# A change to a kernel

A Trainium2 kernel in raw Bass. Each change is traced through the code before it is run; then its result is given, and at the end why.

## The inputs

From the reference program:

~~~python
kernel_name = 'mk_macaron_d1_jaxref_r8_7f8258'
~~~

The reference program's inputs, by name, type and shape:

~~~text
L0_attn_x: float32 [8, 512, 128]
L0_attn_Wq: float32 [128, 1024]
L0_attn_Wk: float32 [128, 1024]
L0_attn_Wv: float32 [128, 1024]
L0_attn_Wo: float32 [1024, 128]
L0_ffn_gate_weight: float32 [32, 128]
L0_ffn_gate_bias: float32 [32]
L0_ffn_w_gate: float32 [32, 128, 64]
L0_ffn_w_up: float32 [32, 128, 64]
L0_ffn_w_down: float32 [32, 64, 128]
L0_ffn_shared_w_gate: float32 [128, 64]
L0_ffn_shared_w_up: float32 [128, 64]
L0_ffn_shared_w_down: float32 [64, 128]
L0_ffn_anchor_w_gate: float32 [16, 128, 32]
L0_ffn_anchor_w_up: float32 [16, 128, 32]
L0_ffn_anchor_w_down: float32 [16, 32, 128]
~~~

## The kernel

This version passes the check below. Parts that the changes do not touch are left out, as marked.

~~~python
from contextlib import ExitStack
import numpy as np
import concourse.bass as bass
from concourse import mybir
ALU = mybir.AluOpType
ACT = mybir.ActivationFunctionType
AX = mybir.AxisListType
F32 = mybir.dt.float32
F32R = mybir.dt.float32r
BF16 = mybir.dt.bfloat16
U32 = mybir.dt.uint32
P = 128
TB = 4
CH = TB * P
E, G, TOPK, MI = 32, 4, 6, 64
EG = E // G
L, AI = 16, 32
ROWS = 64
HT = (E * MI + L * AI + MI + P - 1) // P
H, DK = 16, 64
# ... lines 21 to 27 left out
GT = HT // CONV_GROUPS
def constants():
    ident = np.eye(P, dtype=np.float32)
    sel = np.zeros((P, HT, P), np.float32)
    for row in range(HT * P):
        if row < E * MI:
            src = row // MI
        elif row < E * MI + L * AI:
# ... lines 36 to 38 left out
        sel[src, row // P, row % P] = 1.0
        sel[ROWS + src, row // P, row % P] = 1.0
# ... lines 41 to 43 left out
    small = np.concatenate([ident, mask, iota.reshape(P, -1), tie.reshape(P, -1)], 1)
    return small.astype(np.float32), sel.reshape(P, -1)
def build(nc, x_in, wg_in, wu_in, wd_in, gate_in, bias_in, wqT_in, wkT_in, wvT_in, wo_in,
# ... lines 47 to 49 left out
    NC = T // CH
    HC = HT * P
    ctx = ExitStack()
    with ctx:
        def sb(name, shape, dt=F32):
            return ctx.enter_context(nc.sbuf_tensor(name, shape, dt))
# ... lines 56 to 58 left out
        ident = small[:, 0:P]
# ... lines 60 to 62 left out
        ident_bf, mask_bf = half[:, 0:P], half[:, P:2 * P]
        sel = sb("sel", [P, HC], F32R)
        gate_w = sb("gate_w", [P, E])
        bias = sb("bias", [P, E])
        wg = [sb(f"wg_{n}", [P, HC], F32R) for n in ("hi", "lo")]
        wu = [sb(f"wu_{n}", [P, HC], F32R) for n in ("hi", "lo")]
        wd = [sb(f"wd_{n}", [P, HC], F32R) for n in ("hi", "lo")]
# ... lines 70 to 72 left out
        mh = [sb(f"m_{n}", [P, H * P], F32R) for n in ("hi", "lo")]
# ... lines 74 to 76 left out
        mean_var = sb("mean_var", [P, TB, 2])
        mean = sb("mean", [P, NT])
        var_eps = sb("var_eps", [P, NT])
# ... lines 80 to 90 stand in the diff
        t2 = [sb(f"t2_{i}", [P, TB * G, 2]) for i in range(4)]
        t1 = [sb(f"t1_{i}", [P, TB * G, 1]) for i in range(4)]
        gscore = sb("gscore", [P, TB * G, 1])
# ... lines 94 to 104 left out
        wsum_e = sb("wsum_e", [P, TB, 1])
        wrec = sb("wrec", [P, TB, 1])
        wfac = sb("wfac", [P, TB, 1])
# ... lines 108 to 120 stand in the diff
        ffn_f = prob[:, :, :].rearrange("p a b -> p (a b)")
        silu = [ffn_f[:, i * CH:(i + 1) * CH] for i in (0, 1)]
        z = [ffn_f[:, i * CH:(i + 1) * CH] for i in (2, 3, 4)]
        NZ = 5
        pT_flat = [t[:, :, :].rearrange("p a b -> p (a b)") for t in pT]
# ... lines 126 to 132 stand in the diff
            gate_up_ps spread_ps silu_done gated_done z_done z_hi z_lo down_ps
            y_evac yT_ps x_added
            mb_ps mb_hi mb_lo zeroed
            a_xn a_xT_ps a_xT_sb a_xT_hi a_xT_lo a_xres a_xn_hi a_xn_lo
            yh_ps yh_hi yh_lo s_ps max_done exp_done rec_done norm_done
            pT_ps pT_hi pT_lo ctx_ps ctx_sb out_ps out_added stored""".split()
# ... lines 139 to 142 left out
        def f32(ap):
            return ap.bitcast(F32)
        def mm3(pe, o, w, m, start, stop):
# ... lines 146 to 151 stand in the diff
            return g * HT + (j - 1 if j > 1 else -j)
        def part_slot(j):
            return j % 4 if j < HT - 1 else 4
        def part_slot_free(g, j):
            return tiles(g, j) - (HT if j == HT - 1 else 4 if j > 3 else 5)
        ROUTE = 40
        def weight_heads(k):
            k %= H // TB
            return [(k // 2) * 2 * TB + 2 * i + k % 2 for i in range(TB)]
# ... lines 161 to 166 stand in the diff
                cols = slice(k * GT * P, (k + 1) * GT * P)
                for w, src in enumerate((wg_in, wu_in, wd_in)):
                    sp.dma_start(stage[:, k % 2, w, :], src[:, cols]).then_inc(w_loads[k], 16)
            sp.dma_start(small[:, :], small_in).then_inc(s["consts_loaded"], 16)
            sp.dma_start(gate_w[:, :], gate_in).then_inc(s["consts_loaded"], 16)
            sp.dma_start(bias[:, :], bias_in.partition_broadcast(P)).then_inc(s["consts_loaded"], 16)
            for c in range(NC):
                sp.dma_start(x[:, c * TB:(c + 1) * TB, :],
                             x_in[c * CH:(c + 1) * CH, :].rearrange("(t p) d -> p t d", p=P)) \
# ... lines 176 to 185 left out
            with sp.Fori(0, NC) as c:
                sp.wait_ge(s["x_added"], (c + NC) + 1)
                sp.dma_start(out[bass.ds(c * CH, CH), :].rearrange("(t p) d -> p t d", p=P),
                             x[:, bass.ds(c * TB, TB), :]).then_inc(s["stored"], 16)
            sp.wait_ge(s["stored"], 16 * NC)
        @block.tensor
        def _(pe):
            def to_columns(dst, src, n=TB):
                for t in range(n):
                    m = pe.transpose(dst[:, t * P:(t + 1) * P], src[:, t, :], ident)
                return m
            def prep_xT(g):
                pe.wait_ge(s["xn_ready"], g + 1)
                to_columns(psM, xn).then_inc(s["xT_ps"], 1)
            def prep_logits(g):
                pe.wait_ge(s["xT_sb"], g + 1)
                for t in range(TB):
                    m = pe.matmul(psM[:, t * E:(t + 1) * E], xT[:, t * P:(t + 1) * P], gate_w[:, :],
                                  start=True, stop=True, skip_group_check=True)
                m.then_inc(s["logits_ps"], 1)
            def prep_cwT(g):
                pe.wait_ge(s["route"], (g + 1) * ROUTE)
# ... lines 208 to 231 stand in the diff
                c = slice(j * P, (j + 1) * P)
                mm3(pe, psY[:, :], [w[:, c] for w in wd], [zp[0][part_slot(j)], zp[1][part_slot(j)]],
                    j == 0, j == HT - 1).then_inc(s["down_ps"], 1)
            def post_yT(g):
                pe.wait_ge(s["y_evac"], g + 1)
                to_columns(psM, yT.rearrange("p (t d) -> p t d", t=TB)).then_inc(s["yT_ps"], 1)
            def ffn_chunk(g, first, last, setup=False):
                for j in range(HT):
# ... lines 240 to 242 left out
                    if j == 2 and not last:
                        prep_xT(g + 1)
                    if j == 4 and not last:
                        prep_logits(g + 1)
                    if j == 7 and not first:
                        if not last:
                            pe.wait_ge(s["sigmoid_done"], g + 2)
                        post_yT(g - 1)
                    if j == HT - 1 and not last:
# ... lines 252 to 255 left out
                        prep_cwT(g + 1)
# ... lines 257 to 260 left out
                    elif not first:
                        down(g - 1, HT - LAG + j, False)
            def ffn(g0):
                prep_xT(g0)
                prep_logits(g0)
                pe.wait_ge(s["sigmoid_done"], g0 + 1)
                prep_cwT(g0)
                if g0 == 0:
                    pe.wait_ge(s["sel_loaded"], 16)
                ffn_chunk(g0, True, False, setup=g0 == 0)
                with pe.Fori(g0 + 1, g0 + NC - 1) as g:
                    ffn_chunk(g, False, False)
                ffn_chunk(g0 + NC - 1, False, True)
                for j in range(HT - LAG, HT):
                    down(g0 + NC - 1, j, False)
                pe.wait_ge(s["x_added"], g0 + NC - 1)
                post_yT(g0 + NC - 1)
            def a_prep(b):
                pe.wait_ge(s["a_xn"], b + 1)
                to_columns(psYh, xn).then_inc(s["a_xT_ps"], 1)
# ... lines 281 to 311 stand in the diff
                for i, (kb, q) in enumerate(blocks):
                    o = q * (q + 1) // 2 * P + kb * P
                    m = pe.transpose(psPT[part][:, i * P:(i + 1) * P], prob[:, h % 2, o:o + P], ident)
                m.then_inc(s["pT_ps"], 1)
# ... lines 316 to 331 stand in the diff
                m = mm3(pe, psC[:, q0:CH], [t[:, kb, :] for t in xnp],
                        [t[:, h % 2, o:o + w] for t in pT], kb == 0, kb == 3)
                if kb == 3:
                    m.then_inc(s["ctx_ps"], 1)
            def head_out(b, h, first):
# ... lines 337 to 340 left out
                for t in range(TB):
                    m = pe.matmul(psO[:, t * P:(t + 1) * P], ctxT[:, h % 2, t * P:(t + 1) * P],
                                  bh[:, h * P:(h + 1) * P], start=(h == 0 and t == 0),
                                  stop=(h == H - 1 and t == TB - 1), skip_group_check=True)
                m.then_inc(s["out_ps"], 1)
            def attn_slot(b, sl, first, last):
                nxt = lambda k: (b, sl + k) if sl + k < H else (b + 1, sl + k - H)
                prv = lambda k: (b, sl - k) if sl >= k else (b - 1, sl - k + H)
                have_y = not (last and sl + 2 >= H)
                have_s = not (last and sl + 1 >= H)
# ... lines 351 to 384 stand in the diff
                    if k == 0:
                        pe.wait_ge(s["gated_done"], NC * HT)
                    if k > 1:
                        pe.wait_ge(s["mb_hi"], k - 1)
                        pe.wait_ge(s["mb_lo"], min(k - 1, H // TB))
                    for i in range(TB):
                        h = weight_heads(k)[i]
                        r = slice((h % 2) * DK, (h % 2) * DK + DK)
                        a, c = (0, 1) if k < H // TB else (2, 3)
                        m = pe.matmul(psG[k % 2][:, i * P:(i + 1) * P], attn_w[r, a, h // 2, :],
                                      attn_w[r, c, h // 2, :], start=True, stop=True,
                                      skip_group_check=True)
                    m.then_inc(s["mb_ps"], 1)
                pe.wait_ge(s["x_added"], NC)
                a_prep(0)
                pe.wait_ge(s["zeroed"], 1)
                pe.wait_ge(s["cw_const"], 1)
# ... lines 402 to 409 stand in the diff
                with pe.Fori(1, NC - 1) as b:
                    for sl in range(H):
                        attn_slot(b, sl, False, False)
                for sl in range(H):
                    attn_slot(NC - 1, sl, False, True)
                for kb in range(TB):
                    head_pv(NC - 1, H - 1, kb, False)
# ... lines 417 to 423 left out
        def _(act):
            def row_std(n):
                act.wait_ge(s["stat_bn"], n * NC)
# ... lines 427 to 449 stand in the diff
                    act.wait_ge(s["down_ps"], part_slot_free(g, j))
                nc.scalar.activation(zp[0][part_slot(j)], z[j % 3], ACT.Copy).then_inc(s["z_hi"], 1)
            def y_copy(g):
                act.wait_ge(s["down_ps"], tiles(g, HT - 1))
                nc.scalar.activation(yT, psY[:, :], ACT.Copy).then_inc(s["y_evac"], 1)
            def split_group_hi(k):
                act.wait_ge(w_loads[k], 48)
                c = slice(k * GT * P, (k + 1) * GT * P)
                for w, dst in enumerate((wg, wu, wd)):
                    nc.scalar.activation(dst[0][:, c], stage[:, k % 2, w, :], ACT.Copy) \
                        .then_inc(s["wsplit_hi"], 1)
            def ffn_chunk(g, first, last, setup=False):
                for j in range(HT):
                    if j == 3 and not last:
# ... lines 464 to 466 left out
                    if j == 5 and not last:
                        prep_sigmoid(g + 1)
                    act.wait_ge(s["gate_up_ps"], tiles(g, j))
                    if not (first and j < 2):
                        act.wait_ge(s["gated_done"], two_ago(g, j))
                    nc.scalar.activation(silu[j % 2], psG[j % 2][:, :], ACT.Silu) \
                        .then_inc(s["silu_done"], 1)
                    if j > 0:
                        z_hi(g, j - 1, first and (j - 1 < 4 or j == HT))
# ... lines 476 to 507 stand in the diff
                act.wait_ge(s["max_done"], n * TB + TB - qb)
                if not early:
# ... lines 510 to 516 stand in the diff
                n = b * H + h
                act.wait_ge(s["pT_ps"], n * 3 + part + 1)
                if not early:
                    act.wait_ge(s["ctx_ps"], n - 1)
                o, w = ((0, 512), (640, 512), (1152, 256))[part]
                nc.scalar.activation(pT[0][:, h % 2, o:o + w], psPT[part][:, 0:w], ACT.Copy) \
                    .then_inc(s["pT_hi"], 1)
            def ctx_copy(b, h, early):
# ... lines 525 to 528 left out
                nc.scalar.activation(ctxT[:, h % 2, :], psC[:, :], ACT.Copy).then_inc(s["ctx_sb"], 1)
            def attn_slot(b, sl, first, last):
                nxt = lambda k: (b, sl + k) if sl + k < H else (b + 1, sl + k - H)
                prv = lambda k: (b, sl - k) if sl >= k else (b - 1, sl - k + H)
                have_y = not (last and sl + 2 >= H)
                have_s = not (last and sl + 1 >= H)
# ... lines 535 to 544 stand in the diff
                pT_hi(b, sl, 1, first and sl < 2)
                if have_s:
# ... lines 547 to 558 stand in the diff
                    src = psG[k % 2][:, :].rearrange("p (j d) -> p j d", d=P)
                    if k < H // TB:
                        nc.scalar.activation(head_columns(mh[0], k), src, ACT.Copy,
                                             scale=float(DK) ** -0.5).then_inc(s["mb_hi"], 1)
                    else:
# ... lines 564 to 571 stand in the diff
                y_hi(0, 1, True)
                for sl in range(H):
                    attn_slot(0, sl, True, False)
                with act.Fori(1, NC - 1) as b:
# ... lines 576 to 589 left out
        def _(dve):
            def finish_std(n):
                k = (n - 1) * 5
                dve.wait_ge(s["stat_act"], n)
                nc.vector.reciprocal(rstd0[:, :], std[:, :]).then_inc(s["stat_dve"], 1)
                dve.wait_ge(s["stat_dve"], k + 1)
                nc.vector.tensor_tensor(newton[:, :], rstd0[:, :], rstd0[:, :], ALU.mult) \
                    .then_inc(s["stat_dve"], 1)
                dve.wait_ge(s["stat_dve"], k + 2)
                nc.vector.tensor_tensor(newton[:, :], newton[:, :], var_eps[:, :], ALU.mult) \
                    .then_inc(s["stat_dve"], 1)
                dve.wait_ge(s["stat_dve"], k + 3)
                nc.vector.tensor_scalar(newton[:, :], newton[:, :], -0.5, 1.5, ALU.mult, ALU.add) \
                    .then_inc(s["stat_dve"], 1)
                dve.wait_ge(s["stat_dve"], k + 4)
                nc.vector.tensor_tensor(rstd[:, :], rstd0[:, :], newton[:, :], ALU.mult) \
                    .then_inc(s["stat_dve"], 1)
                dve.wait_ge(s["stat_dve"], k + 5)
            def chunk_stats(c, k):
                nc.vector.tensor_copy(pace[:, :], ident[:, 0:1])
                for t in range(TB):
                    m = nc.vector.bn_stats(bn[:, t, :], x[:, bass.ds(c * TB + t, 1), :]
# ... lines 612 to 614 left out
                nc.vector.tensor_copy(pace[:, :], ident[:, 0:1])
# ... lines 616 to 619 left out
                nc.vector.tensor_copy(mean[:, bass.ds(c * TB, TB)], mean_var[:, :, 0])
                nc.vector.tensor_scalar(var_eps[:, bass.ds(c * TB, TB)], mean_var[:, :, 1],
                                        EPS, None, ALU.add).then_inc(s["stat_bn"], 1)
            def normalise(c, done):
                for t in range(TB):
                    m = nc.vector.tensor_scalar(
                        xn[:, t, :], x[:, bass.ds(c * TB + t, 1), :].rearrange("p a d -> p (a d)"),
                        mean[:, bass.ds(c * TB + t, 1)], rstd[:, bass.ds(c * TB + t, 1)],
                        ALU.subtract, ALU.mult)
                m.then_inc(s[done], 1)
            def split_group_lo(k):
                c = slice(k * GT * P, (k + 1) * GT * P)
                for w, dst in enumerate((wg, wu, wd)):
                    dve.wait_ge(s["wsplit_hi"], k * 3 + w + 1)
                    nc.vector.tensor_tensor(dst[1][:, c], stage[:, k % 2, w, :], f32(dst[0][:, c]),
                                            ALU.subtract).then_inc(s["wsplit_lo"], 1)
            def step(ins):
                ins.then_inc(s["route"], 1)
            tt = nc.vector.tensor_tensor
            def route_scores(g):
                dve.wait_ge(s["sigmoid_done"], g + 1)
                step(tt(sc[:, :, :], score[:, :, :], bias[:, :].unsqueeze(1).broadcast_to([P, TB, E]),
                        ALU.add))
                dve.wait_ge(s["route"], g * ROUTE + 1)
                v = sc[:, :, :].rearrange("p t (a b) -> p (t a) b", a=G)
                step(tt(t4[0][:, :, :], v[:, :, 0:4], v[:, :, 4:8], ALU.max))
                step(tt(t4[1][:, :, :], v[:, :, 0:4], v[:, :, 4:8], ALU.min))
            def route_top2(g):
                hi, lo = t4
                dve.wait_ge(s["route"], g * ROUTE + 3)
                step(tt(t2[0][:, :, :], hi[:, :, 0:2], hi[:, :, 2:4], ALU.max))
                step(tt(t2[1][:, :, :], hi[:, :, 0:2], hi[:, :, 2:4], ALU.min))
                step(tt(t2[2][:, :, :], lo[:, :, 0:2], lo[:, :, 2:4], ALU.max))
                dve.wait_ge(s["route"], g * ROUTE + 6)
                step(tt(t2[3][:, :, :], t2[1][:, :, :], t2[2][:, :, :], ALU.max))
            def route_group_score(g):
                hi, lo = t2[0], t2[3]
                dve.wait_ge(s["route"], g * ROUTE + 7)
                step(tt(t1[0][:, :, :], hi[:, :, 0:1], hi[:, :, 1:2], ALU.max))
                step(tt(t1[1][:, :, :], hi[:, :, 0:1], hi[:, :, 1:2], ALU.min))
                step(tt(t1[2][:, :, :], lo[:, :, 0:1], lo[:, :, 1:2], ALU.max))
                dve.wait_ge(s["route"], g * ROUTE + 10)
                step(tt(t1[3][:, :, :], t1[1][:, :, :], t1[2][:, :, :], ALU.max))
                dve.wait_ge(s["route"], g * ROUTE + 11)
                step(tt(gscore[:, :, :], t1[0][:, :, :], t1[3][:, :, :], ALU.add))
            def route_group_rank(g):
# ... lines 666 to 669 left out
                step(tt(gcmp[0][:, :, :, :], other, own, ALU.is_gt))
                step(tt(gcmp[1][:, :, :, :], other, own, ALU.is_equal))
                dve.wait_ge(s["route"], g * ROUTE + 14)
                step(tt(gcmp[2][:, :, :, :], gcmp[1][:, :, :, :], tie, ALU.mult))
                dve.wait_ge(s["route"], g * ROUTE + 15)
                step(tt(gcmp[1][:, :, :, :], gcmp[0][:, :, :, :], gcmp[2][:, :, :, :], ALU.add))
            def route_mask(g):
                dve.wait_ge(s["route"], g * ROUTE + 16)
                step(nc.vector.tensor_reduce(grank[:, :, 0], gcmp[1][:, :, :, :]
                                             .rearrange("p t a b -> p (t a) b"), AX.X, ALU.add))
                dve.wait_ge(s["route"], g * ROUTE + 17)
                step(nc.vector.tensor_scalar(gpen[:, :, :], grank[:, :, :], 1.5, NEG,
                                             ALU.is_gt, ALU.mult))
                dve.wait_ge(s["route"], g * ROUTE + 18)
                step(tt(masked[:, :, :].rearrange("p t (a b) -> p (t a) b", a=G),
                        sc[:, :, :].rearrange("p t (a b) -> p (t a) b", a=G),
                        gpen[:, :, :].broadcast_to([P, TB * G, EG]), ALU.add))
            def route_topk(g):
                dve.wait_ge(s["route"], g * ROUTE + 19)
                nc.vector.tensor_copy(pace[:, :], ident[:, 0:1])
                for t in range(TB):
                    step(nc.vector.max(top[:, t, :], masked[:, t, :]))
            def route_places(g):
                dve.wait_ge(s["route"], g * ROUTE + 23)
                nc.vector.tensor_copy(pace[:, :], ident[:, 0:1])
# ... lines 695 to 698 left out
            def route_onehot(g):
                dve.wait_ge(s["route"], g * ROUTE + 28)
                step(tt(onehot[:, :, :, :], iota.unsqueeze(1).broadcast_to([P, TB, E, TOPK]),
                        topf[:, :, 0:TOPK].unsqueeze(2).broadcast_to([P, TB, E, TOPK]),
                        ALU.is_equal))
            def route_chosen(g):
                dve.wait_ge(s["route"], g * ROUTE + 29)
                step(nc.vector.tensor_reduce(chosen[:, :, :], onehot[:, :, :, :], AX.X, ALU.add))
                step(tt(anch[:, :, :], onehot[:, :, 0:E:2, 0], onehot[:, :, 1:E:2, 0], ALU.add))
            def route_weights(g):
                dve.wait_ge(s["route"], g * ROUTE + 31)
                step(tt(wts[:, :, :], chosen[:, :, :], score[:, :, :], ALU.mult))
                step(nc.vector.tensor_scalar(cw[:, :, E:E + L], anch[:, :, :], 0.05, None, ALU.mult))
                dve.wait_ge(s["route"], g * ROUTE + 33)
                step(nc.vector.tensor_reduce(wsum[:, :, 0], wts[:, :, :], AX.X, ALU.add))
                dve.wait_ge(s["route"], g * ROUTE + 34)
                step(nc.vector.tensor_scalar(wsum_e[:, :, :], wsum[:, :, :], 1e-20, None, ALU.add))
            def route_scale(g):
                dve.wait_ge(s["route"], g * ROUTE + 35)
                step(nc.vector.reciprocal(wrec[:, :, :], wsum_e[:, :, :]))
                dve.wait_ge(s["route"], g * ROUTE + 36)
                step(nc.vector.tensor_scalar(wfac[:, :, :], wrec[:, :, :], 0.1, None, ALU.mult))
                dve.wait_ge(s["route"], g * ROUTE + 37)
                step(tt(cw[:, :, 0:E], wts[:, :, :], wfac[:, :, :].broadcast_to([P, TB, E]), ALU.mult))
            def route_parts(g, first):
# ... lines 724 to 726 left out
                step(nc.vector.tensor_copy(cw2[:, :, 0:ROWS].bitcast(F32R), cw[:, :, :]))
                dve.wait_ge(s["route"], g * ROUTE + 39)
                step(tt(cw2[:, :, ROWS:], cw[:, :, :], cw2[:, :, 0:ROWS], ALU.subtract))
# ... lines 730 to 740 stand in the diff
                dve.wait_ge(s["yT_ps"], g + 1)
                tt(xs, xs, psM[:, :].rearrange("p (t d) -> p t d", t=TB), ALU.add) \
                    .then_inc(s["x_added"], 1)
# ... lines 744 to 746 left out
            def ffn_chunk(g, g0, first, last, before):
                for j in range(HT):
                    if j == 0 and not last:
                        dve.wait_ge(s["xT_ps"], g + 1)
                        normalise(g + 1 - g0, "xn_ready")
                    dve.wait_ge(s["silu_done"], tiles(g, j))
                    if not (first and j < 3):
                        dve.wait_ge(s["z_lo"], tiles(g, j) - 3)
# ... lines 755 to 760 stand in the diff
                        route_parts(g + 1, False)
# ... lines 762 to 775 stand in the diff
                ffn_chunk(g0 + NC - 1, g0, False, True, before)
                add_y(g0 + NC - 1, before)
            def a_rows(b, first):
                if not first:
                    dve.wait_ge(s["a_xT_ps"], b)
                    dve.wait_ge(s["a_xn_lo"], b)
                normalise(b, "a_xn")
# ... lines 783 to 794 stand in the diff
                    dve.wait_ge(s["ctx_ps"], b * H)
                nc.vector.tensor_copy(xnp[0][:, :, :], xn[:, :, :]).then_inc(s["a_xn_hi"], 1)
                dve.wait_ge(s["a_xn_hi"], b + 1)
                tt(xnp[1][:, :, :], xn[:, :, :], f32(xnp[0][:, :, :]), ALU.subtract) \
                    .then_inc(s["a_xn_lo"], 1)
            def y_lo(b, h):
                n = b * H + h
                dve.wait_ge(s["yh_hi"], n + 1)
                tt(yh[1][:, h % 2, :], psYh[:, :], f32(yh[0][:, h % 2, :]), ALU.subtract) \
# ... lines 804 to 811 stand in the diff
                dve.wait_ge(s["pT_hi"], n * 3 + part + 1)
# ... lines 813 to 828 stand in the diff
                xs = x[:, bass.ds(b * TB, TB), :]
                tt(xs, xs, psO[:, :].rearrange("p (t d) -> p t d", t=TB), ALU.add) \
                    .then_inc(s["out_added"], 1)
                dve.wait_ge(s["out_added"], b + 1)
                chunk_stats(b, b + 2 * NC)
            def attn_slot(b, sl, first, last):
                nxt = lambda k: (b, sl + k) if sl + k < H else (b + 1, sl + k - H)
                have_y = not (last and sl + 2 >= H)
# ... lines 837 to 864 stand in the diff
                    nc.vector.scalar_tensor_tensor(
                        out=head_columns(mh[1], k),
                        in0=psG[k % 2][:, :].rearrange("p (j d) -> p j d", d=P),
                        scalar=float(DK) ** -0.5, in1=f32(head_columns(mh[0], k)),
                        op0=ALU.mult, op1=ALU.subtract).then_inc(s["mb_lo"], 1)
                dve.wait_ge(s["down_ps"], NC * HT)
                for t in pT:
                    m = nc.vector.memset(t[:, :, 512:640].bitcast(F32), 0.0)
# ... lines 873 to 884 stand in the diff
                with dve.Fori(1, NC - 1) as b:
                    for sl in range(H):
                        attn_slot(b, sl, False, False)
# ... lines 888 to 890 left out
            dve.wait_ge(s["consts_loaded"], 48)
# ... lines 892 to 903 left out
            finish_std(3)
            ffn(NC, None)
# ... lines 906 to 919 stand in the diff
           L0_ffn_anchor_w_down):
    import concourse.bacc as bacc
    from concourse.bass_utils import run_bass_kernel_spmd
    x = np.asarray(L0_attn_x)
    B, S, D = x.shape
    def hidden_columns(experts, anchors, shared):
        parts = [np.asarray(w).transpose(1, 0, 2).reshape(D, -1) for w in (experts, anchors)]
        parts.append(np.asarray(shared))
        w = np.zeros((D, HT * P), np.float32)
        w[:, :sum(p.shape[1] for p in parts)] = np.concatenate(parts, 1)
        return w
    down = np.zeros((HT * P, D), np.float32)
# ... lines 932 to 935 left out
    small, sel = constants()
    arrays = {
# ... lines 938 to 940 left out
        "w_down": down.reshape(HT, P, D).transpose(1, 0, 2).reshape(P, HT * D),
# ... lines 942 to 947 left out
        "small": small, "sel": sel,
# ... lines 949 to 957 left out
~~~

## The check

Each version is built for the chip and then run in the instruction-level simulator with its race detector on. The run must end, and the outputs must be finite and agree with the reference within bounds. A version can fail by a data race, a semaphore race, a deadlock, NaN or inf, wrong values, a read of memory that it has not written, or a refusal by the build. The simulator fills memory that was never written with NaN and refuses most reads of bytes that still belong to an earlier tile. The race detector takes semaphore waits and drains, with what follows from them, as order. Queue order serves between TensorE's matmuls and transposes, except in the row-tile case below; on another engine it does not order a compute instruction's write after an earlier compute instruction's read, whatever the distance. It also counts as data races, when nothing orders them, two engines on one PSUM bank and 32-partition quadrant, reads included; two matmuls from different row tiles of one tiling mode into one bank and quadrant; and two Pool instructions in which different Q7 cores both read or both write the same 16 partitions, the cores being counted from each operand's start partition. A wait on an engine's compute instruction covers its earlier compute instructions. Most reads of SBUF or PSUM bytes last written under another tensor's name are refused, padding included.

## Change 1, to the kernel above

~~~diff
--- before.py
+++ after.py
@@ -80,11 +80,11 @@
         std = sb("std", [P, NT])
         rstd0 = sb("rstd0", [P, NT])
         newton = sb("newton", [P, NT])
+        pool_pace = sb("pool_pace", [P, 1])
         pace = sb("pace", [P, 1])
         rstd = sb("rstd", [P, NT])
         xn = sb("xn", [P, TB, P])
-        xT = sb("xT", [P, CH])
-        xTp = [sb(f"xT_{n}", [P, CH], F32R) for n in ("hi", "lo")]
+        xT_parts = [sb(f"xT_{n}", [P, 2 * CH], F32R) for n in ("hi", "lo")]
         score = sb("score", [P, TB, E])
         sc = sb("sc", [P, TB, E])
         t4 = [sb(f"t4_{i}", [P, TB * G, 4]) for i in range(2)]
@@ -108,13 +108,14 @@
         anch = sb("anch", [P, TB, L])
         cw = sb("cw", [P, TB, ROWS])
         cw2 = sb("cw2", [P, TB, 2 * ROWS])
-        cwT = sb("cwT", [P, CH], F32R)
         prob = sb("prob", [P, 2, PW])
         pT = [sb(f"pT_{n}", [P, 2, PT_W], F32R) for n in ("hi", "lo")]
         yh = [sb(f"y_{n}", [P, 2, CH], F32R) for n in ("hi", "lo")]
-        xnp = [sb(f"xn_{n}", [P, TB, P], F32R) for n in ("hi", "lo")]
+        row_parts = sb("row_parts", [P, 2, TB, P], F32R)
+        xnp = [row_parts[:, i, :, :] for i in (0, 1)]
         ctxT = sb("ctxT", [P, 2, CH])
-        yT = ctxT[:, 0, :]
+        yT, xT = ctxT[:, 0, :], ctxT[:, 1, :]
+        cwT_ring = row_parts[:, :, :, :].rearrange("p a b c -> p (a b c)")
         nmax = sb("nmax", [P, 2, TB])
         rsum = sb("rsum", [P, 2, TB])
         rrec = sb("rrec", [P, 2, TB])
@@ -126,7 +127,7 @@
         zp = [[t[:, i * CH:(i + 1) * CH] for i in range(NZ)] for t in pT_flat]
         bank = [ctx.enter_context(nc.psum_tensor(f"bank{i}", [P, 512], F32)) for i in range(8)]
         psG, psU, psW, psY, psM = bank[0:2], bank[2:4], bank[4:6], bank[6], bank[7]
-        psS, psPT, psYh, psC, psO = bank[0:2], bank[2:5], bank[5], bank[6], bank[7]
+        psS, psPT, psYh, psC, psO = bank[0:3], [bank[3], bank[4], bank[3]], bank[5], bank[6], bank[7]
         names = """consts_loaded sel_loaded attn_w_loaded
             wsplit_hi wsplit_lo stat_dve stat_act stat_rows stat_bn cw_const
             xn_ready xT_ps xT_sb logits_ps sigmoid_done route cwT_ps cwT_sb xT_hi xT_lo
@@ -146,6 +147,10 @@
             pe.matmul(o, w[0], m[0], start=start, stop=False, skip_group_check=True)
             pe.matmul(o, w[0], m[1], start=False, stop=False, skip_group_check=True)
             return pe.matmul(o, w[1], m[0], start=False, stop=stop, skip_group_check=True)
+        def of_chunk(ring, c, o=0, w=CH):
+            if isinstance(c, int):
+                return ring[:, (c % 2) * CH + o:(c % 2) * CH + o + w]
+            return ring[:, bass.ds((c % 2) * CH + o, w)]
         def tiles(g, j):
             return g * HT + j + 1
         def two_ago(g, j):
@@ -161,6 +166,9 @@
         def head_columns(t, k):
             h = weight_heads(k)[0]
             return t[:, :].rearrange("p (j two d) -> p j two d", two=2, d=P)[:, h // 2:h // 2 + TB, h % 2, :]
+        def scores_of(qb):
+            o = 2 * P if qb == 0 else 0
+            return psS[(2, 2, 1, 0)[qb]][:, o:o + (qb + 1) * P]
         @block.sync
         def _(sp):
             def load_group(sp, k):
@@ -208,24 +216,22 @@
                 to_columns(psM, cw2).then_inc(s["cwT_ps"], 1)
             def gate_up(g, j, first):
                 if j == 0:
-                    pe.wait_ge(s["xT_hi"], g + 1)
                     pe.wait_ge(s["xT_lo"], g + 1)
                 if not (first and j < 2):
-                    pe.wait_ge(s["silu_done"], two_ago(g, j))
                     pe.wait_ge(s["gated_done"], two_ago(g, j))
                 c = slice(j * P, (j + 1) * P)
-                mm3(pe, psG[j % 2][:, :], [w[:, c] for w in wg], [t[:, :] for t in xTp], True, True)
-                mm3(pe, psU[j % 2][:, :], [w[:, c] for w in wu], [t[:, :] for t in xTp], True, True) \
+                xp = [of_chunk(t, g) for t in xT_parts]
+                mm3(pe, psG[j % 2][:, :], [w[:, c] for w in wg], xp, True, True)
+                mm3(pe, psU[j % 2][:, :], [w[:, c] for w in wu], xp, True, True) \
                     .then_inc(s["gate_up_ps"], 1)
             def spread(g, j, first):
                 if j == 0:
                     pe.wait_ge(s["cwT_sb"], g + 1)
                 if not (first and j < 2):
                     pe.wait_ge(s["z_done"], two_ago(g, j))
-                pe.matmul(psW[j % 2][:, :], sel[:, j * P:(j + 1) * P], cwT[:, :],
+                pe.matmul(psW[j % 2][:, :], sel[:, j * P:(j + 1) * P], of_chunk(cwT_ring, g),
                           start=True, stop=True).then_inc(s["spread_ps"], 1)
             def down(g, j, first):
-                pe.wait_ge(s["z_hi"], tiles(g, j))
                 pe.wait_ge(s["z_lo"], tiles(g, j))
                 if j == 0 and not first:
                     pe.wait_ge(s["y_evac"], g)
@@ -281,31 +287,35 @@
             def head_y(b, h):
                 n = b * H + h
                 if h == 0:
-                    pe.wait_ge(s["a_xT_hi"], b + 1)
                     pe.wait_ge(s["a_xT_lo"], b + 1)
-                else:
+                if not (isinstance(b, int) and n == 0):
                     pe.wait_ge(s["yh_lo"], n)
                 c = slice(h * P, (h + 1) * P)
-                mm3(pe, psYh[:, :], [w[:, c] for w in mh], [t[:, :] for t in xTp], True, True) \
-                    .then_inc(s["yh_ps"], 1)
-            def head_scores(b, h, qb, first):
-                n = b * H + h
-                pe.wait_ge(s["yh_hi"], n + 1)
-                pe.wait_ge(s["yh_lo"], n + 1)
-                if not (first and h == 0 and qb > 1):
-                    pe.wait_ge(s["exp_done"], n * TB + (TB - 1 - qb) - 1)
-                w = max(2, qb + 1) * P
-                ps = psS[qb % 2]
-                q = slice(qb * P, (qb + 1) * P)
-                mm3(pe, ps[:, 0:w], [t[:, h % 2, q] for t in yh], [t[:, 0:w] for t in xTp], True, False)
-                pe.matmul(ps[:, q], ident_bf, mask_bf, start=False, stop=True,
-                          skip_group_check=True).then_inc(s["s_ps"], 1)
+                mm3(pe, psYh[:, :], [w[:, c] for w in mh], [of_chunk(t, b) for t in xT_parts],
+                    True, True).then_inc(s["yh_ps"], 1)
+            def head_scores(b, h, u, first):
+                n = b * H + h
+                if u == 0:
+                    pe.wait_ge(s["yh_lo"], n + 1)
+                if not (first and h == 0):
+                    pe.wait_ge(s["exp_done"], (n - 1) * TB + (1, 2, 4)[u])
+                for qb in ((3,), (2,), (1, 0))[u]:
+                    w = max(2, qb + 1) * P
+                    o = 2 * P if qb == 0 else 0
+                    q = slice(qb * P, (qb + 1) * P)
+                    mm3(pe, psS[u][:, o:o + w], [t[:, h % 2, q] for t in yh],
+                        [of_chunk(t, b, 0, w) for t in xT_parts], True, False)
+                    m = pe.matmul(psS[u][:, o + qb * P:o + (qb + 1) * P], ident_bf, mask_bf,
+                                  start=False, stop=True, skip_group_check=True)
+                m.then_inc(s["s_ps"], 1)
             def head_probT(b, h, part, first):
                 n = b * H + h
-                pe.wait_ge(s["norm_done"], n * TB + TB)
-                if not (first and h == 0):
-                    pe.wait_ge(s["pT_hi"], (n - 1) * 3 + part + 1)
-                    pe.wait_ge(s["pT_lo"], (n - 1) * 3 + part + 1)
+                if part == 0:
+                    pe.wait_ge(s["norm_done"], n * TB + TB)
+                if part == 2:
+                    pe.wait_ge(s["pT_lo"], n * 3 + 1)
+                elif not (first and h == 0):
+                    pe.wait_ge(s["pT_lo"], (n - 1) * 3 + (3 if part == 0 else 2))
                 blocks = [[(0, q) for q in range(TB)],
                           [(3, 3)] + [(1, q) for q in range(1, TB)],
                           [(2, q) for q in range(2, TB)]][part]
@@ -316,16 +326,11 @@
             def head_pv(b, h, kb, first):
                 n = b * H + h
                 if kb == 0:
-                    pe.wait_ge(s["pT_hi"], n * 3 + 1)
-                    pe.wait_ge(s["pT_lo"], n * 3 + 1)
+                    pe.wait_ge(s["pT_lo"], n * 3 + 3)
                     if h == 0:
-                        pe.wait_ge(s["a_xn_hi"], b + 1)
                         pe.wait_ge(s["a_xn_lo"], b + 1)
                     if not (first and h == 0):
                         pe.wait_ge(s["ctx_sb"], n)
-                else:
-                    pe.wait_ge(s["pT_hi"], n * 3 + (2 if kb == 1 else 3))
-                    pe.wait_ge(s["pT_lo"], n * 3 + (2 if kb == 1 else 3))
                 q0 = min(kb, TB - 2) * P
                 o = KB_OFF[kb] - (P if kb == 3 else 0)
                 w = CH - q0
@@ -351,34 +356,30 @@
                 have_v = not (first and sl < 1)
                 have_o = not (first and sl < 2)
                 if have_s:
-                    head_scores(*nxt(1), 3, False)
-                if sl == 11 and not last:
-                    pe.wait_ge(s["a_xT_sb"], b + 2)
-                if have_y and sl + 2 != H:
+                    head_scores(*nxt(1), 0, False)
+                if sl == 8 and not last:
+                    pe.wait_ge(s["yh_lo"], b * H + 10)
+                    a_prep(b + 1)
+                if sl == 9 and not last:
+                    pe.wait_ge(s["a_xT_lo"], b + 2)
+                if have_y:
                     head_y(*nxt(2))
+                head_probT(b, sl, 0, first)
                 if have_v:
                     head_pv(*prv(1), 0, first and sl < 2)
-                if sl == 10 and not last:
-                    pe.wait_ge(s["yh_lo"], b * H + 13)
-                    a_prep(b + 1)
-                head_probT(b, sl, 0, first)
-                if have_s:
-                    head_scores(*nxt(1), 2, False)
+                if have_s:
+                    head_scores(*nxt(1), 1, False)
                 head_probT(b, sl, 1, first)
                 if have_v:
                     head_pv(*prv(1), 1, first)
                 if have_s:
-                    head_scores(*nxt(1), 1, False)
+                    head_scores(*nxt(1), 2, False)
                 head_probT(b, sl, 2, first)
-                if have_s:
-                    head_scores(*nxt(1), 0, False)
                 if have_v:
                     head_pv(*prv(1), 2, first)
                     head_pv(*prv(1), 3, first)
                 if have_o:
                     head_out(*prv(2), first and sl - 2 < H)
-                if have_y and sl + 2 == H:
-                    head_y(*nxt(2))
             def attention():
                 pe.wait_ge(s["attn_w_loaded"], 64)
                 for k in range(2 * H // TB):
@@ -402,8 +403,8 @@
                 pe.wait_ge(s["mb_hi"], 2 * H // TB)
                 pe.wait_ge(s["mb_lo"], H // TB)
                 head_y(0, 0)
-                for qb in (3, 2, 1, 0):
-                    head_scores(0, 0, qb, True)
+                for u in range(3):
+                    head_scores(0, 0, u, True)
                 head_y(0, 1)
                 for sl in range(H):
                     attn_slot(0, sl, True, False)
@@ -427,23 +428,19 @@
                 nc.scalar.activation(std[:, :], var_eps[:, :], ACT.Sqrt).then_inc(s["stat_act"], 1)
             def prep_copy(g):
                 act.wait_ge(s["xT_ps"], g + 1)
-                nc.scalar.activation(xT[:, :], psM[:, :], ACT.Copy).then_inc(s["xT_sb"], 1)
+                nc.scalar.activation(xT, psM[:, :], ACT.Copy).then_inc(s["xT_sb"], 1)
+                nc.scalar.activation(of_chunk(xT_parts[0], g), psM[:, :], ACT.Copy) \
+                    .then_inc(s["xT_hi"], 1)
             def prep_sigmoid(g, first=False):
                 act.wait_ge(s["logits_ps"], g + 1)
                 if not first:
                     act.wait_ge(s["route"], g * ROUTE)
                 nc.scalar.activation(score[:, :, :].rearrange("p t e -> p (t e)"), psM[:, 0:TB * E],
                                      ACT.Sigmoid).then_inc(s["sigmoid_done"], 1)
-            def prep_parts(g, first):
-                if not first:
-                    act.wait_ge(s["gate_up_ps"], g * HT)
-                else:
-                    act.wait_ge(s["xT_sb"], g + 1)
-                nc.scalar.activation(xTp[0][:, :], xT[:, :], ACT.Copy).then_inc(s["xT_hi"], 1)
-                if not first:
-                    act.wait_ge(s["spread_ps"], g * HT)
+            def prep_cwT(g):
                 act.wait_ge(s["cwT_ps"], g + 1)
-                nc.scalar.activation(cwT[:, :], psM[:, :], ACT.Copy).then_inc(s["cwT_sb"], 1)
+                nc.scalar.activation(of_chunk(cwT_ring, g), psM[:, :], ACT.Copy) \
+                    .then_inc(s["cwT_sb"], 1)
             def z_hi(g, j, early):
                 act.wait_ge(s["z_done"], tiles(g, j))
                 if not early:
@@ -476,32 +473,26 @@
                     elif not first:
                         z_hi(g - 1, HT - 1, False)
                 if not last:
-                    prep_parts(g + 1, False)
+                    prep_cwT(g + 1)
             def ffn(g0):
                 prep_copy(g0)
                 prep_sigmoid(g0, g0 == 0)
-                prep_parts(g0, True)
+                prep_cwT(g0)
                 ffn_chunk(g0, True, False)
                 with act.Fori(g0 + 1, g0 + NC - 1) as g:
                     ffn_chunk(g, False, False)
                 ffn_chunk(g0 + NC - 1, False, True)
                 z_hi(g0 + NC - 1, HT - 1, False)
                 y_copy(g0 + NC - 1)
-            def a_copy(b):
+            def a_xT_high(b):
                 act.wait_ge(s["a_xT_ps"], b + 1)
-                nc.scalar.activation(xT[:, :], psYh[:, :], ACT.Copy).then_inc(s["a_xT_sb"], 1)
-            def a_parts(b, first):
-                if not first:
-                    act.wait_ge(s["s_ps"], b * H * TB)
-                    act.wait_ge(s["yh_ps"], b * H)
-                else:
-                    act.wait_ge(s["a_xT_sb"], b + 1)
-                nc.scalar.activation(xTp[0][:, :], xT[:, :], ACT.Copy).then_inc(s["a_xT_hi"], 1)
+                nc.scalar.activation(of_chunk(xT_parts[0], b), psYh[:, :], ACT.Copy) \
+                    .then_inc(s["a_xT_hi"], 1)
             def y_hi(b, h, early):
                 n = b * H + h
                 act.wait_ge(s["yh_ps"], n + 1)
                 if not early:
-                    act.wait_ge(s["s_ps"], (n - 1) * TB)
+                    act.wait_ge(s["s_ps"], (n - 1) * 3)
                 nc.scalar.activation(yh[0][:, h % 2, :], psYh[:, :], ACT.Copy).then_inc(s["yh_hi"], 1)
             def exp(b, h, qb, early):
                 n = b * H + h
@@ -510,7 +501,7 @@
                     act.wait_ge(s["pT_ps"], (n - 1) * 3)
                 o = qb * (qb + 1) // 2 * P
                 w = (qb + 1) * P
-                nc.scalar.activation(prob[:, h % 2, o:o + w], psS[qb % 2][:, 0:w], ACT.Exp,
+                nc.scalar.activation(prob[:, h % 2, o:o + w], scores_of(qb), ACT.Exp,
                                      bias=nmax[:, h % 2, qb:qb + 1],
                                      accum_out=rsum[:, h % 2, qb:qb + 1]).then_inc(s["exp_done"], 1)
             def pT_hi(b, h, part, early):
@@ -535,10 +526,10 @@
                 early = first and sl < 1
                 if have_s:
                     exp(*nxt(1), 3, early)
-                if have_y and sl + 2 != H:
+                if sl == 8 and not last:
+                    a_xT_high(b + 1)
+                if have_y:
                     y_hi(*nxt(2), False)
-                if sl == 10 and not last:
-                    a_copy(b + 1)
                 pT_hi(b, sl, 0, first and sl < 2)
                 if have_s:
                     exp(*nxt(1), 2, early)
@@ -547,12 +538,8 @@
                     exp(*nxt(1), 1, early)
                     exp(*nxt(1), 0, early)
                 pT_hi(b, sl, 2, first and sl < 2)
-                if have_y and sl + 2 == H:
-                    a_parts(b + 1, False)
                 if not (first and sl < 1):
                     ctx_copy(*prv(1), first and sl < 3)
-                if have_y and sl + 2 == H:
-                    y_hi(*nxt(2), False)
             def attention():
                 for k in range(2 * H // TB):
                     act.wait_ge(s["mb_ps"], k + 1)
@@ -564,8 +551,7 @@
                         nc.scalar.activation(head_columns(bh, k), src, ACT.Copy) \
                             .then_inc(s["mb_hi"], 1)
                 row_std(2)
-                a_copy(0)
-                a_parts(0, True)
+                a_xT_high(0)
                 y_hi(0, 0, True)
                 for qb in (3, 2, 1, 0):
                     exp(0, 0, qb, True)
@@ -730,11 +716,10 @@
             ROUTING = {7: route_scores, 8: route_top2, 9: route_group_score, 10: route_group_rank,
                        11: route_mask, 12: route_topk, 13: route_places, 14: route_onehot,
                        15: route_chosen, 16: route_weights, 17: route_scale}
-            def xT_low(g, first=False):
-                if not first:
-                    dve.wait_ge(s["gate_up_ps"], g * HT)
+            def xT_low(g):
                 dve.wait_ge(s["xT_hi"], g + 1)
-                tt(xTp[1][:, :], xT[:, :], f32(xTp[0][:, :]), ALU.subtract).then_inc(s["xT_lo"], 1)
+                tt(of_chunk(xT_parts[1], g), xT, f32(of_chunk(xT_parts[0], g)), ALU.subtract) \
+                    .then_inc(s["xT_lo"], 1)
             def add_y(g, stats_before):
                 c = g if stats_before is not None else g - NC
                 xs = x[:, bass.ds(c * TB, TB), :]
@@ -755,6 +740,8 @@
                     tt(z[j % 3], psU[j % 2][:, :], silu[j % 2], ALU.mult).then_inc(s["gated_done"], 1)
                     if j == 9 and not first:
                         add_y(g - 1, before)
+                    if j == 5 and not last:
+                        xT_low(g + 1)
                     if j in ROUTING and not last:
                         ROUTING[j](g + 1)
                     if j == 18 and not last:
@@ -762,14 +749,12 @@
                     dve.wait_ge(s["gated_done"], tiles(g, j))
                     dve.wait_ge(s["spread_ps"], tiles(g, j))
                     tt(z[j % 3], z[j % 3], psW[j % 2][:, :], ALU.mult).then_inc(s["z_done"], 1)
-                if not last:
-                    xT_low(g + 1)
             def ffn(g0, before):
                 normalise(0, "xn_ready")
                 for k in ROUTING:
                     ROUTING[k](g0)
                 route_parts(g0, g0 == 0)
-                xT_low(g0, g0 == 0)
+                xT_low(g0)
                 ffn_chunk(g0, g0, True, False, before)
                 with dve.Fori(g0 + 1, g0 + NC - 1) as g:
                     ffn_chunk(g, g0, False, False, before)
@@ -783,12 +768,9 @@
                 dve.wait_ge(s["a_xn"], b + 1)
                 xs = x[:, bass.ds(b * TB, TB), :]
                 tt(xs, xs, xn[:, :, :], ALU.add).then_inc(s["a_xres"], 1)
-            def a_xT_low(b, first):
-                if not first:
-                    dve.wait_ge(s["yh_ps"], b * H)
-                    dve.wait_ge(s["s_ps"], b * H * TB)
+            def a_xT_low(b):
                 dve.wait_ge(s["a_xT_hi"], b + 1)
-                tt(xTp[1][:, :], xT[:, :], f32(xTp[0][:, :]), ALU.subtract) \
+                tt(of_chunk(xT_parts[1], b), psYh[:, :], f32(of_chunk(xT_parts[0], b)), ALU.subtract) \
                     .then_inc(s["a_xT_lo"], 1)
             def a_row_parts(b, first):
                 if not first:
@@ -804,8 +786,8 @@
                     .then_inc(s["yh_lo"], 1)
             def row_max(b, h, qb):
                 n = b * H + h
-                dve.wait_ge(s["s_ps"], n * TB + TB - qb)
-                nc.vector.tensor_reduce(nmax[:, h % 2, qb:qb + 1], psS[qb % 2][:, 0:(qb + 1) * P],
+                dve.wait_ge(s["s_ps"], n * 3 + (3, 3, 2, 1)[qb])
+                nc.vector.tensor_reduce(nmax[:, h % 2, qb:qb + 1], scores_of(qb),
                                         AX.X, ALU.max, negate=True).then_inc(s["max_done"], 1)
             def pT_lo(b, h, part):
                 n = b * H + h
@@ -813,16 +795,11 @@
                 o, w = ((0, 512), (640, 512), (1152, 256))[part]
                 tt(pT[1][:, h % 2, o:o + w], psPT[part][:, 0:w], f32(pT[0][:, h % 2, o:o + w]),
                    ALU.subtract).then_inc(s["pT_lo"], 1)
-            def norm(b, h):
-                n = b * H + h
-                dve.wait_ge(s["exp_done"], n * TB + TB)
-                nc.vector.reciprocal(rrec[:, h % 2, :], rsum[:, h % 2, :]).then_inc(s["rec_done"], 1)
-                dve.wait_ge(s["rec_done"], n + 1)
-                for qb in (3, 2, 1, 0):
-                    o = qb * (qb + 1) // 2 * P
-                    p = prob[:, h % 2, o:o + (qb + 1) * P]
-                    nc.vector.tensor_scalar(p, p, rrec[:, h % 2, qb:qb + 1], None, ALU.mult) \
-                        .then_inc(s["norm_done"], 1)
+            def row_rec(b, h, qb):
+                n = b * H + h
+                dve.wait_ge(s["exp_done"], n * TB + TB - qb)
+                nc.vector.reciprocal(rrec[:, h % 2, qb:qb + 1], rsum[:, h % 2, qb:qb + 1]) \
+                    .then_inc(s["rec_done"], 1)
             def add_out(b):
                 dve.wait_ge(s["out_ps"], b * H + H)
                 dve.wait_ge(s["a_xres"], b + 1)
@@ -837,28 +814,30 @@
                 have_s = not (last and sl + 1 >= H)
                 if have_s:
                     row_max(*nxt(1), 3)
-                if have_y and sl + 2 != H:
+                if sl == 8 and not last:
+                    a_xT_low(b + 1)
+                if have_y:
                     y_lo(*nxt(2))
+                if have_s:
+                    row_rec(*nxt(1), 3)
+                pT_lo(b, sl, 0)
+                if have_s:
+                    row_max(*nxt(1), 2)
+                pT_lo(b, sl, 1)
+                if have_s:
+                    row_rec(*nxt(1), 2)
+                    row_max(*nxt(1), 1)
+                    row_max(*nxt(1), 0)
                 if sl == 2 and not first:
                     add_out(b - 1)
-                if sl == 8 and not last:
+                if sl == 6 and not last:
                     a_rows(b + 1, False)
-                pT_lo(b, sl, 0)
-                if have_s:
-                    row_max(*nxt(1), 2)
-                pT_lo(b, sl, 1)
-                if have_s:
-                    row_max(*nxt(1), 1)
-                    row_max(*nxt(1), 0)
-                pT_lo(b, sl, 2)
-                if have_y and sl + 2 == H:
-                    a_xT_low(b + 1, False)
                 if sl == 0 and not first:
                     a_row_parts(b, False)
-                if have_s:
-                    norm(*nxt(1))
-                if have_y and sl + 2 == H:
-                    y_lo(*nxt(2))
+                pT_lo(b, sl, 2)
+                if have_s:
+                    row_rec(*nxt(1), 1)
+                    row_rec(*nxt(1), 0)
             def attention():
                 for k in range(H // TB):
                     dve.wait_ge(s["mb_hi"], k + 1)
@@ -873,12 +852,13 @@
                 m.then_inc(s["zeroed"], 1)
                 finish_std(2)
                 a_rows(0, True)
-                a_xT_low(0, True)
+                a_xT_low(0)
                 a_row_parts(0, True)
                 y_lo(0, 0)
                 for qb in (3, 2, 1, 0):
                     row_max(0, 0, qb)
-                norm(0, 0)
+                for qb in (3, 2, 1, 0):
+                    row_rec(0, 0, qb)
                 y_lo(0, 1)
                 for sl in range(H):
                     attn_slot(0, sl, True, False)
@@ -906,14 +886,28 @@
         @block.gpsimd
         def _(pool):
             pool.dma_start(sel[:, :], sel_in).then_inc(s["sel_loaded"], 16)
+            pool.wait_ge(s["consts_loaded"], 48)
             def z_low(g, j):
                 pool.wait_ge(s["z_hi"], tiles(g, j))
                 nc.gpsimd.tensor_tensor(zp[1][part_slot(j)], z[j % 3], f32(zp[0][part_slot(j)]),
                                         ALU.subtract).then_inc(s["z_lo"], 1)
-            for g0 in (0, NC):
-                with pool.Fori(g0, g0 + NC) as g:
-                    for j in range(HT):
-                        z_low(g, j)
+            def norm(n, par):
+                for qb in (3, 2, 1, 0):
+                    pool.wait_ge(s["rec_done"], (2 * n + par) * TB + TB - qb)
+                    nc.gpsimd.tensor_tensor(pool_pace[:, :], ident[:, 0:1], ident[:, 0:1], ALU.add)
+                    o = qb * (qb + 1) // 2 * P
+                    p = prob[:, par, o:o + (qb + 1) * P]
+                    nc.gpsimd.tensor_scalar(p, p, rrec[:, par, qb:qb + 1], 1.0, ALU.mult, ALU.mult) \
+                        .then_inc(s["norm_done"], 1)
+            with pool.Fori(0, NC) as g:
+                for j in range(HT):
+                    z_low(g, j)
+            with pool.Fori(0, NC * H // 2) as n:
+                norm(n, 0)
+                norm(n, 1)
+            with pool.Fori(NC, 2 * NC) as g:
+                for j in range(HT):
+                    z_low(g, j)
 def kernel(L0_attn_x, L0_attn_Wq, L0_attn_Wk, L0_attn_Wv, L0_attn_Wo, L0_ffn_gate_weight,
            L0_ffn_gate_bias, L0_ffn_w_gate, L0_ffn_w_up, L0_ffn_w_down, L0_ffn_shared_w_gate,
            L0_ffn_shared_w_up, L0_ffn_shared_w_down, L0_ffn_anchor_w_gate, L0_ffn_anchor_w_up,
~~~

### Trace

1. Hunks in order.
- Buffers: `xTp` becomes `xT_parts` (two slots each), and `pool_pace` is new. `cwT` becomes `cwT_ring` over `row_parts`, which also holds `xnp`. `xT` becomes `ctxT[:, 1, :]`.
- PSUM: `psS` is banks 0-2; `psPT` is banks 3, 4, 3.
- Helpers: `of_chunk` and `scores_of`.
- PE: `gate_up`, `spread`, `down` and `head_y` lose waits or index rings. `head_scores` works by unit u. `head_probT`, `head_pv` and `attn_slot` are reordered.
- ACT: `prep_copy` writes two copies and `prep_parts` becomes `prep_cwT`. `a_xT_high`, `y_hi` and `exp` change.
- DVE: `xT_low` moves to j == 5. `a_xT_low`, `row_max`, `row_rec` and the slot order change.
- Pool: it gains `norm`.

2. Space. Old: `xT` 2048, `xTp` 4096, `cwT` 2048, `xnp` 4096 bytes per partition. New: `xT_parts` 8192, `row_parts` 4096. The sums are equal, so only `pool_pace` grows the total.

3. `xT` slot reuse. `prep_copy(g+1)` writes `xT`; the last readers are `prep_logits(g)` on PE and `xT_low(g)` on DVE. ACT waits `xT_ps` ≥ g+2, which follows the PE transposes, which wait `xn_ready`. `normalise(g+1-g0)` at j == 0 of chunk g comes after `xT_low(g)` at j == 5 of chunk g-1. Both readers are therefore covered by waits.

4. `xT_parts` ring. With g = 0, `prep_copy(1)` writes columns 512:1024 while chunk 0 reads 0:512. With g = 1, `prep_copy(2)` returns to 0:512; among the readers are gate_ups of chunk 0, earlier PE instructions than the transposes that raise `xT_ps` to 3. The low half waits `xT_hi`, behind that same order. `gate_up` waits only `xT_lo`, and DVE reached that after `xT_hi`, so the dropped wait is implied.

5. `psM` in `prep_copy`. Two ACT instructions now read bank 7:
`nc.scalar.activation(xT, psM[:, :], ACT.Copy).then_inc(s["xT_sb"], 1)`
and then the copy of `psM[:, :]` into `of_chunk(xT_parts[0], g)`, which increments `xT_hi`.
Who writes `psM` next? `prep_logits(g)`: `pe.wait_ge(s["xT_sb"], g + 1)`, then matmuls into `psM[:, t * E:(t + 1) * E]`, columns 0:128 of bank 7.

Run g = 0. PE issues `prep_xT(0)` and `xT_ps` becomes 1. ACT's first copy finishes and `xT_sb` becomes 1. PE's wait is met and it writes bank 7, all four quadrants. ACT's second copy, a 512-column read of the same bank, has only been issued at that point.

Does another wait on PE cover it? In `ffn`, `prep_logits(g0)` follows `prep_xT(g0)` directly. `xT_hi` is awaited only by DVE in `xT_low`, and its effect reaches PE through `xT_lo` in `gate_up` at j == 0, after `prep_logits`. A wait on `xT_sb` covers ACT's earlier instructions, not the later copy.

Middle trip g: `prep_logits(g+1)` at j == 4. The PE waits near it include ones on `gated_done` and `z_done` of older tiles, and in `down` on `z_lo` and, for tile 0, on `y_evac` ≥ g. Reaching the `gated_done` and `z_done` counts does not need the second copy, which ACT issues at j == 3 behind its earlier work; `y_evac` comes from `y_copy(g-1)`, which ACT issues behind that copy, so a middle trip is covered. Some PE lines there are left out, but g = 0 needs none of them.

In the old code the hi part was made from `xT` in SBUF, so `xT_sb` sufficed. Now, at g = 0, nothing printed orders ACT's read against PE's write of the same bytes. The Trainium skill's page on PSUM says two engines on one bank and quadrant at once is a collision with no arbitration, and that colliding reads return wrong data.

6. `cwT_ring`. `prep_cwT(g+1)` writes the slot last read by `spread` of chunk g-1. It waits `cwT_ps`, incremented on PE after those matmuls. Attention's `xnp` writes into `row_parts` come after PE's `down` work, through `a_xT_ps` and the DVE and ACT waits. No fault shows there.

7. `psYh` in attention. ACT `a_xT_high` raises `a_xT_hi`; DVE `a_xT_low` waits it before reading `psYh`. PE waits `a_xT_lo` before `head_y`, so here the bank is handed on one engine at a time.

8. `psS` sharing. `scores_of` puts qb 1 and qb 0 both in `psS[2]` (columns 0:256 and 256:384), which is bank 2. DVE issues `row_max(...,1)` then `row_max(...,0)`. ACT `exp` for qb = 1 waits `max_done` ≥ `n * TB + TB - qb` = 4n+3, met by `row_max` of qb 1. DVE's `row_max` of qb 0, the fourth increment, may then be reading bank 2 while `exp` reads it. Is there another order? `exp`'s remaining wait is on `pT_ps` of an older head, so there is none. Formerly qb 1 and qb 0 lay in different banks (`psS[qb % 2]`). This read-against-read pair in one bank and quadrant is a second conflict, met later, at n = 0 of attention.

9. `psPT` part 2 in bank 3. PE waits `pT_lo` ≥ 3n+1, which is DVE's last read of part 0. Part 0 of the next head waits 3n+3 in its own terms, and part 1 waits its own count. The bank is protected.

10. Pool `norm`. `tensor_scalar` on SBUF with a [P, 1] scalar and an immediate is within Pool's reach. `rec_done` counts 4 per head: (2n+par)·4 + 4 - qb gives 1..4 for head 0, matching `row_rec` order 3, 2, 1, 0. PE waits `norm_done` 4n+4. `ident` is guarded by `consts_loaded` 48.

11. Deadlock glance at slot 0. PE part 2 needs `pT_lo` part 0. DVE first needs `row_max` 3, `y_lo` and `row_rec` 3, which need scores unit 0 and `head_y`, both issued earlier on PE. ACT's `exp` 3, `y_hi` and `pT_hi` 0 follow the same order. No cycle appears.

12. Weighing. Steps 5 and 8 are both unordered accesses to one PSUM bank. Step 5 comes first, in the first `ffn(0)`, with no wait between ACT's second read and PE's write on any schedule. No printed line suggests a build refusal before it. The expected failure is a data race on `psM`, bank 7.

Verdict before the run: it fails with a data race (chance of passing: 4 in 100).

### Result

The version failed with a data race.

~~~text
PsumBankConflict: PSUM bank conflict (core 0): PE WRITE(bank7) and the earlier Activation READ(bank7) both use PSUM bank 7, partitions 0-31, and nothing orders them: the earlier instruction is Activation instruction #12 and engine PE is only synchronized with Activation instructions through #11.
Prior Instruction I-5216 : ACT Activation out=[dt.float32r@xT_hi_set:[[1024, 128], [1, 512]]] in=[dt.float32@bank7_set:[[512, 128], [1, 512]], 0, 1, 0] func=ActivationFunctionType.Copy  update:S[s_xT_hi]++1
Current Instruction I-112 :  PE Matmult wait:S[s_xT_sb]>=1 out=[dt.float32@bank7_set:[[512, 128], [1, 32]]] in=[dt.float32@gate_w_set:[[32, 128], [1, 32]], dt.float32@ctxT_set+512:[[1024, 128], [1, 128]]] start_tensor_calc=True stop_tensor_calc=True tile_size=(128, 128) tile_position=(0, 0) 
~~~

## Trying a fix

Step 5 found this: PE's I-112 waits `xT_sb` >= 1, ACT instruction #11, while I-5216, #12, still reads bank 7. `prep_logits` must await `xT_hi`. Bank sharing slips twice more: step 8's `exp`, and `head_y` overwriting `psYh` at slot 8, before slot 9's `a_xT_lo` wait.

~~~diff
--- before.py
+++ after.py
@@ -207,5 +207,5 @@
                 to_columns(psM, xn).then_inc(s["xT_ps"], 1)
             def prep_logits(g):
-                pe.wait_ge(s["xT_sb"], g + 1)
+                pe.wait_ge(s["xT_hi"], g + 1)
                 for t in range(TB):
                     m = pe.matmul(psM[:, t * E:(t + 1) * E], xT[:, t * P:(t + 1) * P], gate_w[:, :],
@@ -361,5 +361,5 @@
                     pe.wait_ge(s["yh_lo"], b * H + 10)
                     a_prep(b + 1)
-                if sl == 9 and not last:
+                if sl == 8 and not last:
                     pe.wait_ge(s["a_xT_lo"], b + 2)
                 if have_y:
@@ -497,5 +497,5 @@
             def exp(b, h, qb, early):
                 n = b * H + h
-                act.wait_ge(s["max_done"], n * TB + TB - qb)
+                act.wait_ge(s["max_done"], n * TB + (4, 4, 2, 1)[qb])
                 if not early:
                     act.wait_ge(s["pT_ps"], (n - 1) * 3)
~~~

`xT_hi` follows both ACT copies. `exp` for qb 1 now waits for both `row_max` reads of bank 2, which DVE issues together. At slot 8, `a_xT_lo` now stands between `a_prep` and `head_y`; ACT and DVE need only scores unit 0, already issued, so no cycle shows. No count or space changes. The main risk is a further conflict behind left-out lines or in the reordered attention slots. Chance of passing: 80 in 100.

The patched version failed with a data race.

~~~text
RaceCondition: Single-core race (core 0)
WRITE(pool_pace) without proper synchronization with prior op WRITE(pool_pace) which is Pool instruction #182, but this WRITE is only synchronized with Pool instructions through #181.
Prior Instruction I-11496 :  PL TensorTensor wait:S[s_rec_done]>=R[Pool_tmp_11493] out=[dt.float32@pool_pace_set:[[1, 128], [1, 1]]] in=[dt.float32@small_set:[[512, 128], [1, 1]], dt.float32@small_set:[[512, 128], [1, 1]]] op=AluOpType.add 
Current Instruction I-11501 :  PL TensorTensor wait:S[s_rec_done]>=R[Pool_tmp_11498] out=[dt.float32@pool_pace_set:[[1, 128], [1, 1]]] in=[dt.float32@small_set:[[512, 128], [1, 1]], dt.float32@small_set:[[512, 128], [1, 1]]] op=AluOpType.add 
~~~

### A second try, on top of the first

The bank 7 report is gone, and the run now stops at a fault it hid, in Pool's `norm`. Each trip over qb writes the same [P, 1] `pool_pace`. I-11496 and I-11501 are two such writes, with only a `tensor_scalar` between. I-11501's `rec_done` wait concerns DVE's `row_rec`: it synchronizes Pool only through #181, while the prior write is #182, and queue position is no order on Pool. Change 1 brought in the shared scratch column. A repair that keeps the one column has to supply completion of the previous trip. `norm_done` rises once per trip, on the instruction behind the pace write, so a wait for (2n + par) * TB + 3 - qb covers that write. This keeps the pace line and needs no more space than separate columns would.

~~~diff
--- before.py
+++ after.py
@@ -895,4 +895,5 @@
                 for qb in (3, 2, 1, 0):
                     pool.wait_ge(s["rec_done"], (2 * n + par) * TB + TB - qb)
+                    pool.wait_ge(s["norm_done"], (2 * n + par) * TB + TB - 1 - qb)
                     nc.gpsimd.tensor_tensor(pool_pace[:, :], ident[:, 0:1], ident[:, 0:1], ALU.add)
                     o = qb * (qb + 1) // 2 * P
~~~

For head 0 the new counts are 0, 1, 2, 3: exactly the `tensor_scalar` instructions already issued, so Pool never waits for a later one and no cycle arises. Each wait covers the earlier pace write, across heads too. PE's `norm_done` counts stay the same. The remaining risk lies in the attention slots and the second FFN, which the run may not have reached. Chance of passing: 82 in 100.

The patched version passed the check.

The patched version passed (not run on a chip), with all four patched lines together; neither the `max_done` nor the slot-8 line was tested alone. The patch cures the faults by real order. It gives up overlap: PE awaits both `psYh` reads in slot 8, Pool each earlier `tensor_scalar`. A `pool_pace` column per qb and parity was another place. The first forecast's "No count or space changes" is false: qb 1's count rose from 3 to 4.

## Why change 1 failed

The deciding rule stands in the check and on the Trainium skill's PSUM page: two engines may not use one bank and quadrant at once. On hardware that raises `PSUM_COLLISION` without arbitration, and colliding reads return wrong data; the values on a chip can be wrong if the accesses overlap (not run). Before the change, `prep_parts` took the high part from `xT` in SBUF, so `prep_copy`'s one read of `psM` was the one that the logits' wait covered.

The second fault falls under the check's order rule: semaphore waits and drains order accesses, and queue order serves between TensorE's matmuls and transposes, except in the row-tile case, but not between these two compute writes on Pool. A repeated write to one scratch column on Pool therefore needs a wait or a drain that covers the write before it. Every trip writes the same sum there and no printed line reads it, so no wrong value on a chip follows from that repeat. The added `norm_done` wait answers the check alone.

The trace in hindsight. The verdict was right, and step 5 decided it with the very pair that the first message names.

Step 7 is false in "PE waits `a_xT_lo` before `head_y`". In slot 8, `a_prep(b + 1)` is followed at once by `head_y` for head 10. The wait stood under `sl == 9`, and the one inside `head_y` needs h == 0. PE could thus overwrite `psYh` before its copies: a missed fault, not run by itself. The patched version moves that wait to slot 8.

Step 10 checked `norm`'s counts and found them sound, but missed the repeated write to `pool_pace`, which the second run reported.

Step 8's conflict follows from the code, but no run reported it; the patched version waits count 4 for qb 1 as well. Step 11 tried slot 0 alone. Step 5's middle trip touched left-out lines, but g = 0 suffices.

To carry over. When a change adds a second reader of a PSUM bank, check that the next writer's wait covers the last read, that reads by two engines are ordered too, and that a wait meant to guard the bank stands before that write in every slot. Check new scratch buffers too: a repeated write outside TensorE needs a wait or a drain that covers the write before it.
